# A change to a kernel

A Trainium2 kernel in raw Bass. Each change is traced through the code before it is run; then its result is given, and at the end why.

## The inputs

From the reference program:

~~~python
kernel_name = 'mk_decoder_postln_d1_seqx_r8_61fc00'
~~~

The reference program's inputs, by name, type and shape:

~~~text
x: float32 [4, 256, 256]
ctx_1024: float32 [4, 256, 128]
L0_attn_weight_qkv: float32 [3072, 256]
L0_attn_weight_proj: float32 [256, 2048]
L0_xattn_in_proj_w: float32 [256, 128]
L0_xattn_conv_w: float32 [256, 1, 4]
L0_xattn_conv_b: float32 [256]
L0_xattn_x_proj_w: float32 [40, 256]
L0_xattn_dt_proj_w: float32 [256, 8]
L0_xattn_dt_proj_b: float32 [256]
L0_xattn_A_log: float32 [256, 16]
L0_xattn_D: float32 [256]
L0_ffn_W_up: float32 [256, 256]
L0_ffn_W_down: float32 [256, 256]
L0_ffn_W_gate: float32 [8, 256]
L0_ffn_W_expert: float32 [256, 256]
~~~

## The kernel

This version passes the check below. Parts that the changes do not touch are left out, as marked.

~~~python
from contextlib import ExitStack
import concourse.bass as bass
from concourse import mybir
ALU = mybir.AluOpType
ACT = mybir.ActivationFunctionType
AX = mybir.AxisListType
F32 = mybir.dt.float32
F16 = mybir.dt.float16
BF16 = mybir.dt.bfloat16
I32 = mybir.dt.int32
P = 128
B, S, HID = 4, 256, 256
# ... lines 13 to 15 left out
NG = B * NKV
T = B * S
KT = HID // P
DM, NS, DC, DTR = 128, 16, 4, 8
DT = 256 // P
NE = 8
EPS = 1e-5
PE, ACTE, DVE, POOL = (mybir.EngineType.PE, mybir.EngineType.Activation, mybir.EngineType.DVE, mybir.EngineType.Pool)
LAG = 3
PE_TILE = DT * (NG - 1 - LAG) - 1
TILES = DT * NS
# ... lines 27 to 34 left out
def decoder_kernel(nc, xT, x, wqkvT, wpT, ctxT, inT, conv_w, conv_b, xprojT, dtT, dt_b, A_log, D_skip,
                   upT, downT, gateT, expert, out):
    bc_rows = nc.dram_tensor("bc_rows", (2 * NS, T), F32, kind="Internal").ap()
    with ExitStack() as ctx:
        def sb(name, shape, dt=F32):
            return ctx.enter_context(nc.sbuf_tensor(name, shape, dt))
        def sem(name):
            return ctx.enter_context(nc.semaphore(name))
        xT_f = sb("xT_f", [P, KT, T])
# ... lines 44 to 51 left out
        resid = sb("resid", [P, B * KT, HID])
# ... lines 53 to 74 left out
        a_mat = sb("a_mat", [P, DT, NS])
        d_col = sb("d_col", [P, DT])
        u = sb("u", [P, DT, T])
        dt = sb("dt", [P, DT, T])
        du = sb("du", [P, DT, T])
        y_acc = sb("y_acc", [P, DT, T])
# ... lines 81 to 91 stand in the diff
        rstd = sb("rstd", [P, 2 * B])
        veps = sb("veps", [P, 2 * B])
# ... lines 94 to 99 left out
        top_r = sb("top_r", [P, 2 * B, 1])
        rw = sb("rw", [P, 2 * B, 2])
# ... lines 102 to 107 stand in the diff
        x2T = wq_flat[:, 4096:6144].rearrange("p (k t) -> p k t", k=KT)
        wp_flat = wp_f[:].rearrange("p h n -> p (h n)")
        hidden = wp_flat[:, 0:2048].rearrange("p (k t) -> p k t", k=KT)
        res3 = wp_flat[:, 2048:4096].rearrange("p (t n) -> p t n", n=HID)
        res2 = y_acc[:].rearrange("p j (t n) -> p (j t) n", n=HID)
        y_ps = ctx.enter_context(nc.psum_tensor("y_ps", [P, 4, 512], F32))
        bank = [y_ps[:, n, :] for n in range(4)]
        bank += [ctx.enter_context(nc.psum_tensor(f"bank{n}", [P, 512], F32))[:] for n in range(4, 8)]
        ps_s0 = bank[0][:].rearrange("p (h t) -> p h t", h=QPG)
        ps_s1 = [bank[1 + n][:].rearrange("p (h t) -> p h t", h=2) for n in range(2)]
        ps_proj, ps_o = bank[4], bank[7]
        ps_pt = [bank[5], bank[6]]
        x_loaded, x_rest_loaded = sem("x_loaded"), sem("x_rest_loaded")
# ... lines 121 to 126 stand in the diff
        wq_hi_done, wq_lo_done = sem("wq_hi_done"), sem("wq_lo_done")
        wp_hi_done, wp_lo_done = sem("wp_hi_done"), sem("wp_lo_done")
        in_done, pad_done, conv0_done, conv1_done, u_done = (sem("in_done"), sem("pad_done"), sem("conv0_done"),
# ... lines 130 to 135 stand in the diff
        rsum_ready, probs_ready = sem("rsum_ready"), sem("probs_ready")
# ... lines 137 to 157 stand in the diff
            wq_v = wqkvT.rearrange("(k p) n -> p k n", p=P)
            wp_v = wpT.rearrange("(h p) n -> p h n", p=P)
            sp.dma_start(ctx_sb, ctxT).then_inc(ctx_loaded, 16)
            sp.dma_start(in_w[:], inT).then_inc(ctx_loaded, 16)
            sp.dma_start(xT_f[:, :, 0:S], xT_v[:, :, 0:S]).then_inc(x_loaded, 16)
            sp.dma_start(wqkv_f[:, :, 0:GW], wq_v[:, :, 0:GW]).then_inc(wq0_loaded, 16)
            sp.dma_start(cw[:], conv_w.rearrange("(j p) k -> p j k", p=P)).then_inc(cw_loaded, 16)
            sp.dma_start(wqkv_f[:, :, GW:2 * GW], wq_v[:, :, GW:2 * GW]).then_inc(wq1_loaded, 16)
            sp.dma_start(wp_f[:, 0:QPG, :], wp_v[:, 0:QPG, :]).then_inc(wp0_loaded, 16)
            with nc.allow_non_contiguous_dma(reason="three short columns"):
                sp.dma_start(cb[:], conv_b.rearrange("(j p) -> p j", p=P)).then_inc(scanw_loaded, 16)
                sp.dma_start(dtb[:], dt_b.rearrange("(j p) -> p j", p=P)).then_inc(scanw_loaded, 16)
                sp.dma_start(d_col[:], D_skip.rearrange("(j p) -> p j", p=P)).then_inc(scanw_loaded, 16)
            sp.dma_start(xp_w[:], xprojT.rearrange("(j p) n -> p j n", p=P)).then_inc(scanw_loaded, 16)
            sp.dma_start(dt_w[:], dtT).then_inc(scanw_loaded, 16)
            sp.dma_start(a_mat[:], A_log.rearrange("(j p) n -> p j n", p=P)).then_inc(scanw_loaded, 16)
            sp.dma_start(wqkv_f[:, :, 2 * GW:], wq_v[:, :, 2 * GW:]).then_inc(wq_loaded, 16)
# ... lines 175 to 201 stand in the diff
                sp.dma_start(out_v[b], res3[:, 2 * b:2 * b + 2, :]).then_inc(out_stored, 16)
            sp.wait_ge(out_stored, 16 * B)
        @block.tensor
        def _(pe):
# ... lines 206 to 217 left out
            def q_unit(i, pair):
                b, g = batch_group(i)
                for n in range(2):
                    m = products(ps_qkv(i, pair)[:, n * S:(n + 1) * S], wq(g, (2 * pair + n) * D), xt(b * S, S))
                m.then_inc(qk_ready, 1)
# ... lines 223 to 246 left out
            def transposes(i, h):
                k = 4 * i + h
                pe.wait_ge(probs_ready, k + 1)
                if not (isinstance(k, int) and k < 2):
                    pe.wait_ge(pt_out, k - 1)
                o = ps_pt[h % 2]
                pe.transpose(o[:, 0:P], e_sb[:, h, 0:P], ident[:])
                pe.transpose(o[:, P:2 * P], e_sb[:, h, P:2 * P], ident[:])
                pe.transpose(o[:, 2 * P:3 * P], e_sb[:, h, 2 * P:3 * P], ident[:]).then_inc(pt_ready, 1)
# ... lines 256 to 295 left out
            q_unit(0, 1)
            k_unit(0)
            v_unit(0)
            pe.wait_ge(qkv_out, 3)
            pe.wait_ge(consts_b, 2)
# ... lines 301 to 308 stand in the diff
                pv(i, 0)
# ... lines 310 to 326 stand in the diff
                if not last:
                    pe.wait_ge(qkv_out, 4 * i + 7)
                    pe.wait_ge(exp_done, 4 * i + 4)
                    scores(i + 1)
                    at("v")
# ... lines 332 to 335 left out
            def in_step0(place):
# ... lines 337 to 346 left out
                elif place == "end":
                    pe.wait_ge(xdbl_done, 2)
            def in_step1(place):
                if place == "q01":
# ... lines 351 to 357 stand in the diff
                elif place == "end":
                    pe.wait_ge(dt_out, 2)
                    pe.wait_ge(wq_lo_done, NKV)
# ... lines 361 to 374 stand in the diff
            step(0, at=in_step0)
            step(1, at=in_step1)
            step(2, at=in_step2)
            with loop(PE, 3, NG - 1) as i:
                step(i)
            def add_tile(m):
                j = m % DT
                if m < PE_TILE + DT:
                    pe.wait_ge(exp_done, 4 * NG)
# ... lines 384 to 392 stand in the diff
                for c in range(2):
# ... lines 394 to 400 stand in the diff
                for a in range(2):
                    for j in range(2):
                        m = pe.transpose(bank[4 + b][:, a * HID + j * P:a * HID + (j + 1) * P],
                                         gated[:, 2 * b + j, a * P:(a + 1) * P], ident[:])
                m.then_inc(gT_ready, 1)
            def x2_transposes(b):
# ... lines 407 to 413 stand in the diff
                pe.wait_ge(x2T_ready, b + 1)
                for o in range(2):
                    for k in range(KT):
# ... lines 417 to 449 stand in the diff
                act.wait_ge(in_done, 2 * j + c + 1)
                act.activation(x_pad[:, j, 2 * c:2 * c + 2, DC - 1:],
                               bank[4 + 2 * j + c][:].rearrange("p (b l) -> p b l", b=2), ACT.Copy).then_inc(pad_done, 1)
            def wq_high(g):
                w = slice(g * GW, (g + 1) * GW)
                act.activation(wqkv_hi[:, :, w], wqkv_f[:, :, w], ACT.Copy, scale=W_SCALE).then_inc(wq_hi_done, 1)
            act.wait_ge(x_loaded, 16)
            act.activation(xT_hi[:, :, 0:S], xT_f[:, :, 0:S], ACT.Copy).then_inc(x_hi_done, 1)
# ... lines 458 to 465 left out
            def qk_high(i, unit):
                act.wait_ge(qk_ready, 3 * i + unit + 1)
                o, n = ((q_hi[:, 0:512], 512), (q_hi[:, 512:1024], 512), (k_hi[:], 256))[unit]
                act.activation(o, ps_qkv(i, unit)[:, 0:n], ACT.Copy, scale=QK_OUT).then_inc(qk_hi, 1)
# ... lines 470 to 483 left out
            def o_high(i, pair):
                act.wait_ge(pv_done, 4 * i + 2 * pair + 2)
                if not (isinstance(i, int) and i == 0):
                    act.wait_ge(proj_done, 2 * i + pair - 1)
# ... lines 488 to 494 stand in the diff
            for unit in range(3):
                qk_high(0, unit)
# ... lines 497 to 500 left out
            def step(i, slot, last=False):
                pt_copy(i, 0)
                pt_copy(i, 1)
                if not last:
# ... lines 505 to 514 stand in the diff
                slot("o")
                o_high(i, 1)
                if not last:
                    for h in range(QPG):
                        exps(i + 1, h)
                slot("end")
            def in_step0(slot):
                if slot == "k":
                    act.wait_ge(x_rest_loaded, 16)
                    act.activation(xT_hi[:, :, S:], xT_f[:, :, S:], ACT.Copy).then_inc(x_hi_done, 1)
                    act.wait_ge(scanw_loaded, 16 * 6)
                    act.activation(a_mat[:], a_mat[:], ACT.Exp).then_inc(a_exp, 1)
                if slot == "o":
                    act.wait_ge(conv0_done, DC)
                    act.activation(u[:, 0, :], decay[:, 0, :], ACT.Silu, bias=cb[:, 0:1]).then_inc(u_done, 1)
                    act.wait_ge(conv1_done, 2 * DC - 1)
                    act.activation(u[:, 1, :], decay[:, 1, :], ACT.Silu, bias=cb[:, 1:2]).then_inc(u_done, 1)
# ... lines 532 to 536 left out
            def dt_copy(j, c):
                act.wait_ge(dtp_done, 2 * j + c + 1)
                w = slice(c * 512, (c + 1) * 512)
                act.activation(decay[:, j, w], bank[5 + c][:], ACT.Abs, bias=dtb[:, j:j + 1])
                act.activation(du[:, j, w], bank[5 + c][:], ACT.Relu, bias=dtb[:, j:j + 1]).then_inc(dt_out, 1)
            def soft_exp(j):
                act.wait_ge(dt_out, 2 * j + 2)
                act.activation(decay[:, j, :], decay[:, j, :], ACT.Exp, scale=-1.0).then_inc(sp_exp, 1)
            def soft_log(j):
# ... lines 546 to 571 stand in the diff
            step(1, in_step1)
            step(2, in_step2)
            step(LAG, in_step3)
            with loop(ACTE, LAG + 1, NG - 1) as i:
                step(i, scan_slots(i - LAG))
# ... lines 577 to 591 left out
            for b in range(B):
                act.wait_ge(x1_ready, 2 * b + 2)
                act.activation(z_silu[:, 2 * b:2 * b + 2, :], resid[:, 2 * b:2 * b + 2, :], ACT.Silu).then_inc(z_ready, 1)
# ... lines 595 to 601 stand in the diff
                act.activation(hidden[:, :, b * S:(b + 1) * S], bank[4 + b].rearrange("p (k s) -> p k s", k=KT),
                               ACT.Relu).then_inc(relu_done, 1)
            def route_exps(b):
                act.wait_ge(route, 7 * b + 3)
                act.activation(top_e[:, 2 * b:2 * b + 2, :], top_d[:, 2 * b:2 * b + 2, :], ACT.Exp).then_inc(route_exp, 1)
            def last_norm(b):
                act.wait_ge(shift_done, B + b + 1)
# ... lines 609 to 626 stand in the diff
            dve.tensor_tensor(xT_lo[:, :, 0:S], xT_f[:, :, 0:S], xT_hi[:, :, 0:S], ALU.subtract).then_inc(x_lo_done, 1)
            def wq_low(g):
                dve.wait_ge(wq_hi_done, g + 1)
                w = slice(g * GW, (g + 1) * GW)
                dve.scalar_tensor_tensor(out=wqkv_lo[:, :, w], in0=wqkv_f[:, :, w], scalar=W_SCALE, in1=wqkv_hi[:, :, w],
                                         op0=ALU.mult, op1=ALU.subtract).then_inc(wq_lo_done, 1)
            def wp_low(g):
                dve.wait_ge(wp_hi_done, g + 1)
                w = slice(g * QPG, (g + 1) * QPG)
                dve.scalar_tensor_tensor(out=wp_lo[:, w, :], in0=wp_f[:, w, :], scalar=W_SCALE, in1=wp_hi[:, w, :],
                                         op0=ALU.mult, op1=ALU.subtract).then_inc(wp_lo_done, 1)
# ... lines 638 to 663 left out
            def normalise_probs(i, h):
                dve.wait_ge(exp_done, 4 * i + h + 1)
                dve.reciprocal(rsum[:, h, :], esum[:, h, :]).then_inc(rsum_ready, 1)
                dve.wait_ge(rsum_ready, 4 * i + h + 1)
                dve.tensor_scalar(e_sb[:, h, 0:P], e_sb[:, h, 0:P], rsum[:, h, 0:1], None, ALU.mult)
                dve.tensor_scalar(e_sb[:, h, P:], e_sb[:, h, P:], rsum[:, h, 1:2], None, ALU.mult).then_inc(probs_ready, 1)
            def add_projection(i):
# ... lines 671 to 674 left out
                dve.scalar_tensor_tensor(out=r, in0=ps_proj[:], scalar=Y_OUT, in1=r, op0=ALU.mult,
                                         op1=ALU.add).then_inc(proj_added, 1)
# ... lines 677 to 681 left out
            def scan(n, j):
                m = 2 * n + j
                dve.wait_ge(decay_ready, m + 1)
                dve.wait_ge(drive_ready, m + 1)
                if isinstance(m, int) and m >= PE_TILE + DT:
                    dve.wait_ge(ysum_done, m - DT - PE_TILE + 1)
                else:
                    dve.wait_ge(acc_done, m + 1)
# ... lines 690 to 696 stand in the diff
            conv_tap(0)
            wq_low(0)
# ... lines 699 to 707 left out
            def step(i, slot, last=False):
# ... lines 709 to 720 left out
                if not last:
                    qkv_low(i + 1, 2)
                slot(3)
                o_low(i, 1)
# ... lines 725 to 732 stand in the diff
                dve.tensor_scalar(r, e, 1.0 / 3.0, -0.5, ALU.mult, ALU.add).then_inc(series0, 1)
                dve.wait_ge(series0, 1)
                dve.tensor_tensor(r, r, e, ALU.mult).then_inc(series0, 1)
                dve.wait_ge(series0, 2)
                dve.scalar_tensor_tensor(out=r, in0=r, scalar=1.0, in1=e, op0=ALU.add, op1=ALU.mult).then_inc(series0, 1)
            def softplus(j):
# ... lines 739 to 743 left out
                dve.wait_ge(sp_ln, j + 1)
# ... lines 745 to 751 stand in the diff
                if slot == 1:
                    conv_tap(2)
                    conv_tap(3)
                if slot == 2:
                    wq_low(2)
                    dve.wait_ge(a_exp, 1)
                    dve.tensor_scalar(a_mat[:], a_mat[:], -1.0, None, ALU.mult).then_inc(a_done, 1)
                if slot == 3:
# ... lines 760 to 766 stand in the diff
                if slot == 2:
                    wp_low(3)
            def in_step2(slot):
                if slot == 0:
                    series_of_tile0()
# ... lines 772 to 780 stand in the diff
                        (scan, times_c)[s % 2](*((n - 1, 1) if s < 2 else (n, 0)))
                return slot
            step(0, in_step0)
            step(1, in_step1)
            step(2, in_step2)
# ... lines 786 to 788 left out
            def batch_moments(buf, nth, b):
                n, two = B * nth + b, slice(2 * b, 2 * b + 2)
                for t in (2 * b, 2 * b + 1):
                    dve.bn_stats(stats[:, t, :], buf[:, t, :]).then_inc(st_done, 1)
                dve.wait_ge(st_done, 2 * n + 2)
                for t in (2 * b, 2 * b + 1):
                    dve.bn_aggr(mv[:, t, :], stats[:, t, :]).then_inc(mv_done, 1)
                dve.wait_ge(mv_done, 2 * n + 2)
                dve.tensor_scalar(veps[:, two], mv[:, two, 1], EPS, None, ALU.add).then_inc(veps_done, 1)
            def mean_shift(nth, b):
                two = slice(2 * b, 2 * b + 2)
                dve.wait_ge(rstd_done, B * nth + b + 1)
                dve.scalar_tensor_tensor(out=shift[:, two], in0=mv[:, two, 0], scalar=-1.0, in1=rstd[:, two],
                                         op0=ALU.mult, op1=ALU.mult).then_inc(shift_done, 1)
            def normalise(buf, nth, b, done):
                dve.wait_ge(rstd_done, B * nth + b + 1)
                for t in (2 * b, 2 * b + 1):
                    dve.tensor_scalar(buf[:, t, :], buf[:, t, :], mv[:, t, 0:1], rstd[:, t:t + 1], ALU.subtract,
                                      ALU.mult).then_inc(done, 1)
            def in_last_step(slot):
                scan_slots(NG - 1 - LAG)(slot)
                if slot == 2:
                    batch_moments(resid, 0, 0)
                    batch_moments(resid, 0, 1)
            step(NG - 1, in_last_step, last=True)
            batch_moments(resid, 0, 2)
# ... lines 815 to 821 stand in the diff
                elif m == PE_TILE + 3:
                    add_projection(NG - 1)
                    dve.wait_ge(proj_added, NG)
# ... lines 825 to 853 stand in the diff
                dve.reciprocal(top_r[:, two, :], top_s[:, two, :]).then_inc(route, 1)
                dve.wait_ge(route, n + 5)
                dve.tensor_tensor(rw[:, two, :], top_e[:, two, :], top_r[:, two, :].broadcast_to((P, 2, 2)),
# ... lines 857 to 878 stand in the diff
            pool.memset(mask_f[:], 0.0).then_inc(consts, 1)
# ... lines 880 to 889 left out
            def wq_high(g):
                w = slice(g * GW, (g + 1) * GW)
                pool.tensor_scalar(wqkv_hi[:, :, w], wqkv_f[:, :, w], W_SCALE, 1.0, ALU.mult, ALU.mult).then_inc(wq_hi_done, 1)
            def wp_high(g):
                w = slice(g * QPG, (g + 1) * QPG)
                pool.tensor_scalar(wp_hi[:, w, :], wp_f[:, w, :], W_SCALE, 1.0, ALU.mult, ALU.mult).then_inc(wp_hi_done, 1)
# ... lines 896 to 920 left out
            for k in range(KT):
                pool.tensor_tensor(xT_lo[:, k, S:], xT_f[:, k, S:], xT_hi[:, k, S:], ALU.subtract).then_inc(x_rest_lo, 1)
            pool.wait_ge(scanw_loaded, 16 * 6)
            for j in range(DT):
                pool.wait_ge(u_done, j + 1)
                pool.tensor_scalar(y_acc[:, j, :], u[:, j, :], d_col[:, j:j + 1], 1.0, ALU.mult, ALU.mult).then_inc(acc_done, 1)
# ... lines 927 to 940 stand in the diff
            pool.wait_ge(series1, 1)
            pool.tensor_tensor(r, r, e, ALU.mult).then_inc(series1, 1)
            pool.wait_ge(series1, 2)
# ... lines 944 to 962 stand in the diff
                    if DT * (n + 1) + j == PE_TILE + 4:
                        for b in range(B - 1):
# ... lines 965 to 971 stand in the diff
           L0_xattn_x_proj_w, L0_xattn_dt_proj_w, L0_xattn_dt_proj_b, L0_xattn_A_log, L0_xattn_D, L0_ffn_W_up, L0_ffn_W_down,
# ... lines 973 to 995 left out
~~~

## The check

Each version is built for the chip and then run in the instruction-level simulator with its race detector on. The run must end, and the outputs must be finite and agree with the reference within bounds. A version can fail by a data race, a semaphore race, a deadlock, NaN or inf, wrong values, a read of memory that it has not written, or a refusal by the build. The simulator fills memory that was never written with NaN and refuses most reads of bytes that still belong to an earlier tile. The race detector takes semaphore waits and drains, with what follows from them, as order. Queue order serves between TensorE's matmuls and transposes, except in the row-tile case below; on another engine it does not order a compute instruction's write after an earlier compute instruction's read, whatever the distance. It also counts as data races, when nothing orders them, two engines on one PSUM bank and 32-partition quadrant, reads included; two matmuls from different row tiles of one tiling mode into one bank and quadrant; and two Pool instructions in which different Q7 cores both read or both write the same 16 partitions, the cores being counted from each operand's start partition. A wait on an engine's compute instruction covers its earlier compute instructions. Most reads of SBUF or PSUM bytes last written under another tensor's name are refused, padding included.

## Change 1, to the kernel above

~~~diff
--- before.py
+++ after.py
@@ -81,11 +81,9 @@
         decay = sb("decay", [P, DT, T])
         drive = sb("drive", [P, DT, T])
         h_st = sb("h_st", [P, DT, B * (S + DC - 1)])
-        b_row = sb("b_row", [P, T])
+        b_row = sb("b_row", [P, 2, T])
         c_row = sb("c_row", [P, 2, T])
         xdbl = sb("xdbl", [DTR + 2 * NS, T])
-        up_w = sb("up_w", [P, KT, HID])
-        down_w = sb("down_w", [P, KT, HID])
         exp_w = sb("exp_w", [P, KT, HID + NE])
         stats = sb("stats", [P, 2 * B, 6])
         mv = sb("mv", [P, 2 * B, 2])
@@ -102,6 +100,8 @@
         rw_sum = sb("rw_sum", [P, 2 * B, 1])
         ctx_sb = du[:, 0, :]
         x_pad = h_st[:].rearrange("p j (b l) -> p j b l", b=B)
+        up_w = xT_f[:, :, 0:HID]
+        down_w = xT_f[:, :, HID:2 * HID]
         wq_flat = wqkv_f[:].rearrange("p k n -> p (k n)")
         z_silu = wq_flat[:, 0:2048].rearrange("p (t n) -> p t n", n=HID)
         gated = wq_flat[:, 2048:4096].rearrange("p (t n) -> p t n", n=HID)
@@ -121,6 +121,7 @@
         wq0_loaded, wq1_loaded, wq_loaded = sem("wq0_loaded"), sem("wq1_loaded"), sem("wq_loaded")
         wp0_loaded, wp_loaded = sem("wp0_loaded"), sem("wp_loaded")
         ctx_loaded, cw_loaded, scanw_loaded, late_loaded = sem("ctx_loaded"), sem("cw_loaded"), sem("scanw_loaded"), sem("late_loaded")
+        ffn_loaded = sem("ffn_loaded")
         bc_stored, b_loaded, c_loaded, out_stored = sem("bc_stored"), sem("b_loaded"), sem("c_loaded"), sem("out_stored")
         pad_zeroed, consts, consts_b = sem("pad_zeroed"), sem("consts"), sem("consts_b")
         x_hi_done, x_lo_done, x_rest_lo = sem("x_hi_done"), sem("x_lo_done"), sem("x_rest_lo")
@@ -130,6 +131,7 @@
                                                              sem("conv1_done"), sem("u_done"))
         xp_done, xdbl_done, dtp_done, dt_out = sem("xp_done"), sem("xdbl_done"), sem("dtp_done"), sem("dt_out")
         sp_exp, sp_ln, series0, a_exp, a_done = sem("sp_exp"), sem("sp_ln"), sem("series0"), sem("a_exp"), sem("a_done")
+        zero_done = sem("zero_done")
         series1, dt_log, dt_ready, du_done = sem("series1"), sem("dt_log"), sem("dt_ready"), sem("du_done")
         qk_ready, v_ready, qk_hi, qkv_out = sem("qk_ready"), sem("v_ready"), sem("qk_hi"), sem("qkv_out")
         scores_ready, max_done, exp_done = sem("scores_ready"), sem("max_done"), sem("exp_done")
@@ -137,21 +139,22 @@
         pt_ready, pt_out = sem("pt_ready"), sem("pt_out")
         pv_done, o_hi_done, o_lo_done = sem("pv_done"), sem("o_hi_done"), sem("o_lo_done")
         proj_done, proj_added = sem("proj_done"), sem("proj_added")
-        decay_ready, drive_ready, scan_done, hc_ready, acc_done, ysum_done = (
-            sem("decay_ready"), sem("drive_ready"), sem("scan_done"), sem("hc_ready"), sem("acc_done"), sem("ysum_done"))
+        decay_ready, drive_ready, scan_done, hc_ready, hc_last, acc_done, ysum_done = (
+            sem("decay_ready"), sem("drive_ready"), sem("scan_done"), sem("hc_ready"), sem("hc_last"), sem("acc_done"), sem("ysum_done"))
         st_done, mv_done, veps_done = sem("st_done"), sem("mv_done"), sem("veps_done")
         rstd_done, shift_done = sem("rstd_done"), sem("shift_done")
         x1_ready, z_ready, gated_ready, gT_ready, res2_ready = (sem("x1_ready"), sem("z_ready"), sem("gated_ready"),
                                                                 sem("gT_ready"), sem("res2_ready"))
         x2_ready, x2T_ps, x2T_ready = sem("x2_ready"), sem("x2T_ps"), sem("x2T_ready")
         up_done, relu_done, expert_done, down_done = sem("up_done"), sem("relu_done"), sem("expert_done"), sem("down_done")
-        route, route_exp, mix_done = sem("route"), sem("route_exp"), sem("mix_done")
+        route, route_exp = sem("route"), sem("route_exp")
+        expert_mixed, shared_mixed = sem("expert_mixed"), sem("shared_mixed")
         y_ready, y_last_ready = sem("y_ready"), sem("y_last_ready")
         def ps_qkv(i, unit):
             return bank[3 + unit if isinstance(i, int) and i == 0 else 3]
         block = ctx.enter_context(nc.Block())
-        def loop(engine, start, end):
-            return nc.Fori(start, end, engines=[engine], hint_back_edge=True)
+        def loop(engine, start, end, step=1):
+            return nc.Fori(start, end, step, engines=[engine], hint_back_edge=True)
         @block.sync
         def _(sp):
             xT_v = xT.rearrange("(k p) t -> p k t", p=P)
@@ -175,27 +178,36 @@
             sp.dma_start(wp_f[:, QPG:, :], wp_v[:, QPG:, :]).then_inc(wp_loaded, 16)
             sp.dma_start(xT_f[:, :, S:], xT_v[:, :, S:]).then_inc(x_rest_loaded, 16)
             sp.dma_start(resid[:], x.rearrange("(t p) n -> p t n", p=P)).then_inc(late_loaded, 16)
-            sp.dma_start(up_w[:], upT.rearrange("(k p) n -> p k n", p=P)).then_inc(late_loaded, 16)
-            sp.dma_start(down_w[:], downT.rearrange("(k p) n -> p k n", p=P)).then_inc(late_loaded, 16)
             sp.dma_start(exp_w[:, :, HID:], gateT.rearrange("(k p) n -> p k n", p=P)).then_inc(late_loaded, 16)
             sp.dma_start(exp_w[:, :, 0:HID], expert.rearrange("(k p) n -> p k n", p=P)).then_inc(late_loaded, 16)
+            sp.wait_ge(x_rest_lo, 2)
+            sp.dma_start(up_w, upT.rearrange("(k p) n -> p k n", p=P)).then_inc(ffn_loaded, 16)
+            sp.dma_start(down_w, downT.rearrange("(k p) n -> p k n", p=P)).then_inc(ffn_loaded, 16)
             sp.wait_ge(xdbl_done, 2)
             sp.dma_start(bc_rows, xdbl[DTR:, :]).then_inc(bc_stored, 16)
             sp.wait_ge(bc_stored, 16)
-            sp.dma_start(b_row[:], bc_rows[0:1, :].broadcast_to((P, T))).then_inc(b_loaded, 16)
+            sp.dma_start(b_row[:, 0, :], bc_rows[0:1, :].broadcast_to((P, T))).then_inc(b_loaded, 16)
             sp.dma_start(c_row[:, 0, :], bc_rows[NS:NS + 1, :].broadcast_to((P, T))).then_inc(c_loaded, 16)
+            sp.wait_ge(b_loaded, 16)
+            sp.dma_start(b_row[:, 1, :], bc_rows[1:2, :].broadcast_to((P, T))).then_inc(b_loaded, 16)
             sp.wait_ge(c_loaded, 16)
             sp.dma_start(c_row[:, 1, :], bc_rows[NS + 1:NS + 2, :].broadcast_to((P, T))).then_inc(c_loaded, 16)
-            with sp.Fori(1, NS - 2, 2) as n:
+            looped = NS - 4
+            with sp.Fori(1, looped - 1, 2) as n:
                 for m in range(2):
-                    sp.wait_ge(drive_ready, 2 * n + 2 * m)
-                    sp.dma_start(b_row[:], bc_rows[bass.ds(n + m, 1), :].broadcast_to((P, T))).then_inc(b_loaded, 16)
-                    sp.wait_ge(c_loaded, 16 * n + 16 * (m + 1))
-                    sp.wait_ge(hc_ready, 2 * n + 2 * m)
+                    sp.wait_ge(drive_ready, 2 * n + (2 * m + 1))
+                    sp.dma_start(b_row[:, m, :], bc_rows[bass.ds(n + (1 + m), 1), :].broadcast_to((P, T))
+                                 ).then_inc(b_loaded, 16)
+                    sp.wait_ge(hc_ready, 2 * n + (2 * m + 1))
                     sp.dma_start(c_row[:, m, :], bc_rows[bass.ds(n + (NS + 1 + m), 1), :].broadcast_to((P, T))
                                  ).then_inc(c_loaded, 16)
-            sp.wait_ge(drive_ready, 2 * NS - 2)
-            sp.dma_start(b_row[:], bc_rows[NS - 1:NS, :].broadcast_to((P, T))).then_inc(b_loaded, 16)
+            for s in range(looped, NS):
+                sp.wait_ge(b_loaded, 16 * s)
+                sp.wait_ge(drive_ready, 2 * (s - 1))
+                sp.dma_start(b_row[:, s % 2, :], bc_rows[s:s + 1, :].broadcast_to((P, T))).then_inc(b_loaded, 16)
+                sp.wait_ge(c_loaded, 16 * s)
+                sp.wait_ge(hc_ready, 2 * (s - 1))
+                sp.dma_start(c_row[:, s % 2, :], bc_rows[NS + s:NS + s + 1, :].broadcast_to((P, T))).then_inc(c_loaded, 16)
             out_v = out.rearrange("b (a p) n -> b p a n", p=P)
             for b in range(B):
                 sp.wait_ge(y_ready if b < B - 1 else y_last_ready, 2 * b + 2 if b < B - 1 else 2)
@@ -301,8 +313,10 @@
             scores(0)
             def step(i, last=False, at=lambda place: None):
                 transposes(i, 0)
+                if isinstance(i, int) and i == 0:
+                    pe.wait_ge(qkv_out, 4)
+                transposes(i, 1)
                 pe.wait_ge(qkv_out, 4 * i + 4)
-                transposes(i, 1)
                 at("q01")
                 if not last:
                     q_unit(i + 1, 0)
@@ -310,17 +324,16 @@
                 pv(i, 1)
                 at("pv1")
                 transposes(i, 2)
+                if not last:
+                    pe.wait_ge(qkv_out, 4 * i + 5)
+                    q_unit(i + 1, 1)
                 transposes(i, 3)
-                if not last:
-                    pe.wait_ge(qkv_out, 4 * i + 5)
-                    at("q23")
-                    q_unit(i + 1, 1)
                 at("pr01")
                 project(i, 0)
-                at("k")
                 if not last:
                     pe.wait_ge(qkv_out, 4 * i + 6)
                     k_unit(i + 1)
+                at("pv2")
                 pv(i, 2)
                 pv(i, 3)
                 at("pv3")
@@ -351,7 +364,7 @@
                     pe.wait_ge(wq_lo_done, 3)
                 elif place == "pr01":
                     pe.wait_ge(wp_lo_done, 2)
-                elif place == "k":
+                elif place == "pv2":
                     pe.wait_ge(pt_out, 2 * QPG)
                     dt_proj(0, 0)
                     dt_proj(0, 1)
@@ -361,14 +374,14 @@
                     pe.wait_ge(wp_lo_done, NKV)
                     pe.wait_ge(x_rest_lo, 2)
             def in_step2(place):
-                if place == "k":
+                if place == "pv2":
                     pe.wait_ge(pt_out, 3 * QPG)
                     dt_proj(1, 0)
                     dt_proj(1, 1)
                 elif place == "end":
                     pe.wait_ge(dt_out, 4)
             def in_last_step(place):
-                if place == "k":
+                if place == "pv2":
                     add_tile(PE_TILE)
                 elif place == "pr23":
                     add_tile(PE_TILE + 1)
@@ -384,9 +397,12 @@
                     pe.wait_ge(qkv_out, 4 * NG)
                 pe.wait_ge(hc_ready, m + 1)
                 for c in range(2):
+                    if c == 1 and m == TILES - 1:
+                        pe.wait_ge(hc_last, 1)
                     a = pe.matmul(y_ps[:, 2 * j + c, :], ident[:], h_st[:, j, c * 512:(c + 1) * 512],
                                   start=m < PE_TILE + DT, stop=m >= TILES - DT)
-                a.then_inc(ysum_done, 1)
+                    if c == 1 or m == TILES - 1:
+                        a.then_inc(ysum_done, 1)
             step(NG - 1, last=True, at=in_last_step)
             pe.wait_ge(acc_done, DT + PE_TILE)
             for j in range(DT):
@@ -394,7 +410,8 @@
                     pe.matmul(y_ps[:, 2 * j + c, :], ident[:], y_acc[:, j, c * 512:(c + 1) * 512], start=False, stop=False)
             for m in range(PE_TILE + 2, TILES):
                 add_tile(m)
-            pe.wait_ge(late_loaded, 16 * 5)
+            pe.wait_ge(late_loaded, 16 * 3)
+            pe.wait_ge(ffn_loaded, 32)
             pe.wait_ge(proj_added, NG)
             for b in range(B):
                 pe.wait_ge(gated_ready, b + 1)
@@ -407,7 +424,7 @@
                 pe.wait_ge(x2_ready, 2 * b + 2)
                 for k in range(KT):
                     for a in range(2):
-                        m = pe.transpose(bank[b][:, k * S + a * P:k * S + (a + 1) * P],
+                        m = pe.transpose(bank[4 + b][:, k * S + a * P:k * S + (a + 1) * P],
                                          res2[:, 2 * b + a, k * P:(k + 1) * P], ident[:])
                 m.then_inc(x2T_ps, 1)
             def up(b):
@@ -417,33 +434,28 @@
                         m = pe.matmul(bank[4 + b][:, o * S:(o + 1) * S], up_w[:, k, o * P:(o + 1) * P],
                                       x2T[:, k, b * S:(b + 1) * S], start=k == 0, stop=k == KT - 1)
                 m.then_inc(up_done, 1)
-            def expert_and_down(b):
+            def expert_and_gate(b):
                 for t in (2 * b, 2 * b + 1):
-                    if t < 4:
-                        pe.wait_ge(x2T_ready, t + 1)
-                    else:
-                        pe.wait_ge(mix_done, 4 * ((t - 4) // 2) + t % 2 + 1)
+                    if t >= 4:
+                        pe.wait_ge(expert_mixed, t - 3)
                     for k in range(KT):
                         m = pe.matmul(bank[t % 4][:, 0:HID + NE], x2T[:, k, t * P:(t + 1) * P], exp_w[:, k, :],
                                       start=k == 0, stop=k == KT - 1)
                     m.then_inc(expert_done, 1)
+            def down(b):
                 pe.wait_ge(relu_done, b + 1)
                 for t in (2 * b, 2 * b + 1):
                     for k in range(KT):
                         m = pe.matmul(bank[4 + b][:, (t % 2) * HID:(t % 2 + 1) * HID], hidden[:, k, t * P:(t + 1) * P],
                                       down_w[:, k, :], start=k == 0, stop=k == KT - 1)
                 m.then_inc(down_done, 1)
-            x2_transposes(0)
-            x2_transposes(1)
-            up(0)
-            x2_transposes(2)
-            up(1)
-            x2_transposes(3)
-            up(2)
-            expert_and_down(0)
-            up(3)
-            for b in range(1, B):
-                expert_and_down(b)
+            for b in range(B):
+                x2_transposes(b)
+                up(b)
+                if b:
+                    down(b - 1)
+                expert_and_gate(b)
+            down(B - 1)
         @block.scalar
         def _(act):
             def pad(j, c):
@@ -488,7 +500,10 @@
                 act.activation(o_hi[:, 2 * pair:2 * pair + 2, :].rearrange("p h s -> p (h s)"), ps_o[:],
                                ACT.Copy).then_inc(o_hi_done, 1)
             def scan_decay(n, j):
-                act.wait_ge(scan_done, 2 * n + j + 1)
+                if isinstance(n, int) and n == 0:
+                    act.wait_ge(zero_done, j + 1)
+                else:
+                    act.wait_ge(scan_done, 2 * n + (j - 1))
                 act.activation(decay[:, j, :].rearrange("p (b l) -> p b l", b=B)[:, :, 1:],
                                dt[:, j, :].rearrange("p (b l) -> p b l", b=B)[:, :, 1:], ACT.Exp,
                                scale=a_mat[:, j, bass.ds(n, 1)]).then_inc(decay_ready, 1)
@@ -505,10 +520,10 @@
                     qk_high(i + 1, 0)
                 o_high(i, 0)
                 pt_copy(i, 2)
+                slot("q23")
+                if not last:
+                    qk_high(i + 1, 1)
                 pt_copy(i, 3)
-                if not last:
-                    slot("q23")
-                    qk_high(i + 1, 1)
                 slot("k")
                 if not last:
                     qk_high(i + 1, 2)
@@ -546,26 +561,29 @@
                 act.wait_ge(sp_exp, j + 1)
                 act.activation(dt[:, j, :], decay[:, j, :], ACT.Ln, bias=1.0).then_inc(sp_ln, 1)
             def in_step1(slot):
-                if slot == "k":
+                if slot == "o":
                     dt_copy(0, 0)
                     dt_copy(0, 1)
+            def in_step2(slot):
+                if slot == "q23":
                     soft_exp(0)
-            def in_step2(slot):
                 if slot == "k":
+                    soft_log(0)
+                if slot == "o":
                     dt_copy(1, 0)
                     dt_copy(1, 1)
                     soft_exp(1)
-                if slot == "o":
-                    soft_log(0)
+            def in_step3(slot):
+                if slot == "q23":
+                    act.wait_ge(a_done, 1)
+                    act.wait_ge(dt_ready, 1)
+                    scan_decay(0, 0)
+                if slot == "k":
                     soft_log(1)
                     act.preload_act_table(ACT.Exp)
-            def in_step3(slot):
-                if slot == "k":
-                    act.wait_ge(a_done, 1)
-                    act.wait_ge(dt_ready, 1)
-                if slot == "o":
+                if slot == "end":
                     act.wait_ge(dt_ready, 2)
-                scan_slots(0)(slot)
+                    scan_decay(0, 1)
             def scan_slots(n):
                 return lambda slot: scan_decay(n, "ko".index(slot)) if slot in "ko" else None
             step(0, in_step0)
@@ -595,7 +613,7 @@
             act.preload_act_table(ACT.Exp)
             def x2T_copy(b):
                 act.wait_ge(x2T_ps, b + 1)
-                act.activation(x2T[:, :, b * S:(b + 1) * S], bank[b].rearrange("p (k s) -> p k s", k=KT),
+                act.activation(x2T[:, :, b * S:(b + 1) * S], bank[4 + b].rearrange("p (k s) -> p k s", k=KT),
                                ACT.Copy).then_inc(x2T_ready, 1)
             def relu(b):
                 act.wait_ge(up_done, b + 1)
@@ -609,18 +627,15 @@
                 for t in (2 * b, 2 * b + 1):
                     act.activation(res3[:, t, :], res3[:, t, :], ACT.Identity, bias=shift[:, t:t + 1],
                                    scale=rstd[:, t:t + 1]).then_inc(y_ready, 1)
-            x2T_copy(0)
-            x2T_copy(1)
-            relu(0)
-            x2T_copy(2)
-            relu(1)
-            x2T_copy(3)
-            relu(2)
-            route_exps(0)
-            relu(3)
-            for b in range(1, B):
-                route_exps(b)
-                last_norm(b - 1)
+            for b in range(B):
+                x2T_copy(b)
+                if b:
+                    route_exps(b - 1)
+                relu(b)
+            last_norm(0)
+            last_norm(1)
+            route_exps(B - 1)
+            last_norm(2)
         @block.vector
         def _(dve):
             dve.wait_ge(x_hi_done, 1)
@@ -690,7 +705,7 @@
                 dve.tensor_tensor_scan(h_st[:, j, 0:T], decay[:, j, :], drive[:, j, :], 0.0, ALU.mult,
                                        ALU.add).then_inc(scan_done, 1)
             def times_c(n, j):
-                dve.wait_ge(scan_done, 2 * n + j + 3)
+                dve.wait_ge(scan_done, 2 * n + j + 1)
                 dve.wait_ge(c_loaded, 16 * n + 16)
                 dve.tensor_tensor(h_st[:, j, 0:T], h_st[:, j, 0:T], c_row[:, bass.ds(n & 1, 1), :].rearrange("p a t -> p (a t)"),
                                   ALU.mult).then_inc(hc_ready, 1)
@@ -725,8 +740,8 @@
                 if not last:
                     row_max(i + 1)
                     normalise_probs(i + 1, 0)
+                    normalise_probs(i + 1, 1)
                     v_copy(i + 1)
-                    normalise_probs(i + 1, 1)
             def series_of_tile0():
                 e, r = decay[:, 0, :], drive[:, 0, :]
                 dve.wait_ge(sp_exp, 1)
@@ -745,7 +760,7 @@
                 dve.copy_predicated(dt[:, j, :], small.bitcast(I32), r).then_inc(dt_log, 1)
                 dve.wait_ge(dt_log, 2 * j + 2)
                 dve.tensor_tensor(dt[:, j, :], dt[:, j, :], du[:, j, :], ALU.add).then_inc(dt_ready, 1)
-                dve.memset(decay[:, j, :].rearrange("p (b l) -> p b l", b=B)[:, :, 0:1], 0.0).then_inc(scan_done, 1)
+                dve.memset(decay[:, j, :].rearrange("p (b l) -> p b l", b=B)[:, :, 0:1], 0.0).then_inc(zero_done, 1)
             def in_step0(slot):
                 if slot == 0:
                     wp_low(0)
@@ -760,7 +775,7 @@
                     wp_low(1)
             def in_step1(slot):
                 if slot == 0:
-                    dve.wait_ge(late_loaded, 16 * 5)
+                    dve.wait_ge(late_loaded, 16 * 3)
                     wq_low(3)
                 if slot == 1:
                     wp_low(2)
@@ -772,9 +787,9 @@
                 if slot == 3:
                     softplus(0)
             def in_step3(slot):
-                if slot == 1:
+                scan_slots(0)(slot)
+                if slot == 3:
                     softplus(1)
-                scan_slots(0)(slot)
             def scan_slots(n):
                 def slot(s):
                     if s >= 2 or not (isinstance(n, int) and n == 0):
@@ -815,7 +830,8 @@
             for m in range(PE_TILE + 2, TILES):
                 n, j = divmod(m, DT)
                 scan(n, j)
-                times_c(n, j)
+                if m < TILES - 1:
+                    times_c(n, j)
                 if m == PE_TILE + 2:
                     for b in range(B - 1):
                         mean_shift(0, b)
@@ -825,29 +841,33 @@
                     batch_moments(resid, 0, B - 1)
                 elif m == PE_TILE + 4:
                     mean_shift(0, B - 1)
-            dve.wait_ge(ysum_done, TILES - PE_TILE)
+            dve.wait_ge(scan_done, TILES)
+            dve.wait_ge(c_loaded, 16 * NS)
+            for c in range(2):
+                w = slice(c * 512, (c + 1) * 512)
+                dve.tensor_tensor(h_st[:, DT - 1, w], h_st[:, DT - 1, w], c_row[:, (NS - 1) % 2, w],
+                                  ALU.mult).then_inc(hc_last if c else hc_ready, 1)
             gate_in = y_ps[:].rearrange("p (j c) (b l) -> p (c b) j l", j=DT, b=2)
             for b in range(B):
                 dve.wait_ge(z_ready, b + 1)
+                dve.wait_ge(ysum_done, TILES - PE_TILE + b // 2)
                 dve.tensor_tensor(gated[:, 2 * b:2 * b + 2, :], gate_in[:, b, :, :], z_silu[:, 2 * b:2 * b + 2, :],
                                   ALU.mult).then_inc(gated_ready, 1)
             dve.wait_ge(x1_ready, 2 * B)
-            for b in range(B):
+            def second_residual(b):
+                dve.wait_ge(gT_ready, b + 1)
+                dve.tensor_tensor(res2[:, 2 * b:2 * b + 2, :], bank[4 + b].rearrange("p (a n) -> p a n", a=2),
+                                  resid[:, 2 * b:2 * b + 2, :], ALU.add).then_inc(res2_ready, 1)
+            def gates(b):
                 two = slice(2 * b, 2 * b + 2)
-                dve.wait_ge(gT_ready, b + 1)
-                dve.tensor_tensor(res2[:, two, :], bank[4 + b].rearrange("p (a n) -> p a n", a=2),
-                                  resid[:, two, :], ALU.add).then_inc(res2_ready, 1)
-                dve.wait_ge(res2_ready, b + 1)
-                batch_moments(res2, 1, b)
-                normalise(res2, 1, b, x2_ready)
-            for b in range(B):
-                n, two = 7 * b, slice(2 * b, 2 * b + 2)
                 for t in (2 * b, 2 * b + 1):
                     dve.wait_ge(expert_done, t + 1)
                     dve.max(top[:, t, :], bank[t % 4][:, HID:HID + NE]).then_inc(route, 1)
-                dve.wait_ge(route, n + 2)
+                dve.wait_ge(route, 7 * b + 2)
                 dve.tensor_tensor(top_d[:, two, :], top[:, two, 0:2], top[:, two, 0:1].broadcast_to((P, 2, 2)),
                                   ALU.subtract).then_inc(route, 1)
+            def routing_weights(b):
+                n, two = 7 * b, slice(2 * b, 2 * b + 2)
                 dve.wait_ge(route_exp, b + 1)
                 dve.tensor_tensor(top_s[:, two, :], top_e[:, two, 0:1], top_e[:, two, 1:2], ALU.add).then_inc(route, 1)
                 dve.wait_ge(route, n + 4)
@@ -857,22 +877,48 @@
                                   ALU.mult).then_inc(route, 1)
                 dve.wait_ge(route, n + 6)
                 dve.tensor_tensor(rw_sum[:, two, :], rw[:, two, 0:1], rw[:, two, 1:2], ALU.add).then_inc(route, 1)
-                dve.wait_ge(route, n + 7)
+            def mix_expert(b):
+                dve.wait_ge(route, 7 * b + 7)
                 dve.wait_ge(x2_ready, 2 * b + 2)
                 for t in (2 * b, 2 * b + 1):
                     dve.scalar_tensor_tensor(out=res3[:, t, :], in0=bank[t % 4][:, 0:HID], scalar=rw_sum[:, t, :],
-                                             in1=res2[:, t, :], op0=ALU.mult, op1=ALU.add).then_inc(mix_done, 1)
+                                             in1=res2[:, t, :], op0=ALU.mult, op1=ALU.add).then_inc(expert_mixed, 1)
+            def mix_shared(b):
                 dve.wait_ge(down_done, b + 1)
-                dve.wait_ge(mix_done, 4 * b + 2)
-                for t in (2 * b, 2 * b + 1):
-                    dve.tensor_tensor(res3[:, t, :], bank[4 + b][:, (t % 2) * HID:(t % 2 + 1) * HID], res3[:, t, :],
-                                      ALU.add).then_inc(mix_done, 1)
-                dve.wait_ge(mix_done, 4 * b + 4)
+                dve.wait_ge(expert_mixed, 2 * b + 2)
+                r = res3[:, 2 * b:2 * b + 2, :].rearrange("p a n -> p (a n)")
+                dve.tensor_tensor(r, bank[4 + b], r, ALU.add).then_inc(shared_mixed, 1)
+            def last_moments(b):
+                dve.wait_ge(shared_mixed, b + 1)
                 batch_moments(res3, 2, b)
+            second_residual(0)
+            for b in range(B):
+                dve.wait_ge(res2_ready, b + 1)
+                batch_moments(res2, 1, b)
                 if b < B - 1:
-                    mean_shift(2, b)
-                else:
-                    normalise(res3, 2, b, y_last_ready)
+                    second_residual(b + 1)
+                normalise(res2, 1, b, x2_ready)
+                if b == B - 1:
+                    last_moments(0)
+                if b:
+                    gates(b - 1)
+                    if b == B - 1:
+                        mean_shift(2, 0)
+                    routing_weights(b - 1)
+                    mix_expert(b - 1)
+                if b > 1:
+                    mix_shared(b - 2)
+            last_moments(1)
+            mix_shared(2)
+            mean_shift(2, 1)
+            last_moments(2)
+            gates(3)
+            mean_shift(2, 2)
+            routing_weights(3)
+            mix_expert(3)
+            mix_shared(3)
+            last_moments(3)
+            normalise(res3, 2, 3, y_last_ready)
         @block.gpsimd
         def _(pool):
             pool.memset(x_pad[:, :, :, 0:DC - 1], 0.0).then_inc(pad_zeroed, 1)
@@ -927,14 +973,20 @@
             def dt_u(j):
                 pool.wait_ge(dt_ready, j + 1)
                 pool.tensor_tensor(du[:, j, :], dt[:, j, :], u[:, j, :], ALU.mult).then_inc(du_done, 1)
-            def drive_in(n, j):
+            def drive_in(n, j, half):
                 pool.wait_ge(b_loaded, 16 * n + 16)
-                pool.wait_ge(scan_done, 2 * n + j + 1)
-                pool.tensor_tensor(drive[:, j, :], du[:, j, :], b_row[:], ALU.mult).then_inc(drive_ready, 1)
+                if isinstance(n, int) and n == 0:
+                    pool.wait_ge(zero_done, j + 1)
+                else:
+                    pool.wait_ge(scan_done, 2 * n + (j - 1))
+                pool.tensor_tensor(drive[:, j, :], du[:, j, :], b_row[:, half, :], ALU.mult).then_inc(drive_ready, 1)
             def accumulate(n, j):
                 pool.wait_ge(hc_ready, 2 * n + j + 1)
                 pool.wait_ge(acc_done, 2 * n + j + 1)
                 pool.tensor_tensor(y_acc[:, j, :], y_acc[:, j, :], h_st[:, j, 0:T], ALU.add).then_inc(acc_done, 1)
+            dt_u(0)
+            pool.wait_ge(du_done, 1)
+            drive_in(0, 0, 0)
             e, r = decay[:, 1, :], drive[:, 1, :]
             pool.wait_ge(sp_exp, 2)
             pool.tensor_scalar(r, e, 1.0 / 3.0, -0.5, ALU.mult, ALU.add).then_inc(series1, 1)
@@ -944,19 +996,23 @@
             pool.tensor_scalar(r, r, 1.0, 1.0, ALU.mult, ALU.add).then_inc(series1, 1)
             pool.wait_ge(series1, 3)
             pool.tensor_tensor(r, r, e, ALU.mult).then_inc(series1, 1)
-            for j in range(DT):
-                dt_u(j)
-                pool.wait_ge(du_done, j + 1)
-                drive_in(0, j)
+            dt_u(1)
+            pool.wait_ge(du_done, 2)
+            drive_in(0, 1, 0)
             def inverse_std(nth, b):
                 n, two = B * nth + b, slice(2 * b, 2 * b + 2)
                 pool.wait_ge(veps_done, n + 1)
                 pool.tensor_tensor(rstd[:, two], veps[:, two], mhalf[:, two], ALU.pow).then_inc(rstd_done, 1)
             last = PE_TILE // DT
-            with loop(POOL, 0, last) as n:
+            with loop(POOL, 0, last // 2 * 2, 2) as n:
+                for m in range(2):
+                    for j in range(DT):
+                        accumulate(n + m, j)
+                        drive_in(n + m + 1, j, (m + 1) % 2)
+            for n in range(last // 2 * 2, last):
                 for j in range(DT):
                     accumulate(n, j)
-                    drive_in(n + 1, j)
+                    drive_in(n + 1, j, (n + 1) % 2)
             accumulate(last, 0)
             for n in range(last, NS - 1):
                 for j in range(DT):
@@ -965,7 +1021,7 @@
                             inverse_std(0, b)
                     elif DT * (n + 1) + j == PE_TILE + 6:
                         inverse_std(0, B - 1)
-                    drive_in(n + 1, j)
+                    drive_in(n + 1, j, (n + 1) % 2)
             for b in range(B, 3 * B):
                 inverse_std(*divmod(b, B))
 def kernel(x, ctx_1024, L0_attn_weight_qkv, L0_attn_weight_proj, L0_xattn_in_proj_w, L0_xattn_conv_w, L0_xattn_conv_b,
~~~

### Trace

1. Hunks in order.
- Buffers: `b_row` becomes `[P, 2, T]`; `up_w` and `down_w` become views of `xT_f` columns 0:256 and 256:512. New semaphores are `ffn_loaded`, `zero_done`, `hc_last`, `expert_mixed` and `shared_mixed`; `mix_done` goes.
- SP: late loads drop from five to three, the FFN loads wait on `x_rest_lo`, and B and C rows are double buffered.
- PE: the `qkv_out` wait moves after `transposes(i, 1)`; `q_unit(i+1, 1)` moves before `transposes(i, 3)`; places "q23" and "k" go and "pv2" arrives; the last tile increments `ysum_done` twice; the x2 transposes use banks 4 to 7; the FFN is reordered.
- ACT: softplus pieces move; `scan_decay` waits change; the FFN order changes.
- DVE: `times_c` count, `softplus(1)` in slot 3, halved last product, interleaved tail.
- Pool: `dt_u(0)` and `drive_in(0,0)` move before series1; the loop steps by 2.

2. Space. `b_row` adds 4096 B per partition; `up_w` and `down_w` each free 2·256·4 = 2048 B. The sum is unchanged.

3. Could the FFN load overwrite `xT_f` before its readers finish? Columns 256 and up are read by ACT's second high copy and Pool's two `xT_lo` subtracts; Pool reads `xT_hi`, and SP waits `x_rest_lo` 2. Pool's own wait on the high copy is in left-out lines. Columns 0:256 are read by ACT and by DVE's first subtract. ACT's second high copy follows `pt_copy(0, ·)`, hence PE work on Q/K/V built from `xT_lo`, so the DVE read is upstream. Readers later use the same name `xT_f`, after `ffn_loaded` 32. `late_loaded` at 48 matches three loads.

4. B and C rows. Loop n = 1, 3, 5, 7, 9.
- n=1, m=0: `drive_ready` 3 means `drive_in(0,0)`, `(0,1)` and `(1,0)` are done. Slot 0 is free, and `drive_in(1,0)` waited `b_loaded` 32, so no earlier load is outstanding. Row 2 goes to slot 0.
- m=1: `drive_ready` 5, row 3 to slot 1.
- n=5: thresholds 11 and 13, rows 6 and 7.
- n=9, m=1: row 11. The tail starts at s=12 with `b_loaded` 192, which is twelve loads, and `drive_ready` 22, the end of drive row 10. At s=15 it needs 28.

The C row uses `hc_ready` with the same numbers; `times_c(n, ·)` waited `c_loaded` 16n+16. Neither counter has two loads in flight, so the waits are not ambiguous.

5. `scan_done` loses the two memset increments. `scan(n-1, j)` is increment 2(n-1)+j+1 = 2n+j-1, exactly the new wait in `scan_decay` and `drive_in`. `times_c` waits 2n+j+1. For n=0 `zero_done` is j+1. In the register loops n is at least 1 for ACT, and Pool uses n+m+1.

6. Pool halves. With NKV = 4, NG = 16, `PE_TILE` = 23 and `last` = 11. The stepped loop covers n = 0..9, with row n+m+1 in half (m+1)%2, right for even n. The remainder is n=10, half 1 for row 11. `accumulate(11, 0)` makes 23 tiles, so `acc_done` reaches 25, PE's `DT + PE_TILE`.

7. Softplus movement. ACT runs `soft_exp(0)` at step 2 "q23" while DVE's `series_of_tile0` waits `sp_exp` in slot 0 of step 2. Is that a cycle? ACT first needs `pt_copy(2, 2)`, so PE's `transposes(2, 2)`, so `probs_ready` 11 from DVE. No wait on `qkv_out` 4i+5 precedes that transpose. Whether `normalise_probs(2, 2)` stands before `slot(0)` is in lines 709 to 720, left out; not settled.

8. Other early readiness. `soft_log(0)` at "k" feeds `softplus(0)` in slot 3. Pool's `dt_u(0)` then runs; `drive_in(0,0)` overwrites `drive[:, 0]`, which DVE read as r, but waits `zero_done` 1, a later DVE instruction that covers it. Step 3: `scan_decay(0,0)` at "q23", scan in slot 2, product in slot 3, then `softplus(1)` needing `sp_ln` 2 from ACT "k" and series1 from Pool. `scan_decay(0,1)` at "end" follows `dt_ready` 2, and `scan(0,1)` is slot 0 of step 4. No printed cycle. The buffer behind `small` is left out; if it lay in `h_st[:, 0]` it would now meet the first product.

9. dt projection banks. PE writes banks 5 and 6 at "pv2" after `pt_out` 8 (12 in step 2). ACT reads them at "o", and PE's "end" waits `dt_out` 2 (4) before the next transposes. `k_unit` precedes "pv2", so ACT's `qk_high(i+1, 2)` cannot block it. Places "q23" and "k" are unused in the printed PE callbacks; lines 337 to 346 are not visible.

10. Attention order. For i ≥ 1, `ps_qkv` is bank 3, and `q_unit(i+1,0)` still follows `qkv_out` 4i+4. `transposes(i,1)` uses bank 6. At i=0 an added wait on `qkv_out` 4 is kept ahead of it. `q_unit(i+1,1)` waits 4i+5, and ACT's high copy moves to match.

11. Last tile. `times_c` skips m=31; the halves give `hc_ready` 32 and `hc_last` 1. `ysum_done` has 8 single increments (tiles 23..30) plus two, 10 in all. Gates wait 9 for b=0,1 (banks 0 and 2) and 10 for b=2,3 (banks 1 and 3). PE may still write bank 3 while DVE reads 0 and 2: different banks, which the Trainium skill's PSUM page allows.

12. Bank reuse in the FFN. Bank 4+b runs gT, `second_residual(b)`, x2 transpose after `x2_ready` 2b+2, ACT copy, `up` after `x2T_ready`, relu, `down` after `relu_done`, `mix_shared`. Each handover has a wait. Banks 0..3 are free after `gated_ready` 4; t=4 waits `expert_mixed` 1, t=7 waits 4, after both the max and the mix of t-4.

13. Tail cycles. DVE b=1: `normalise(1)` precedes `routing_weights(0)`, which needs ACT `route_exps(0)` after `x2T_copy(1)`; satisfied. b=2: `gates(1)` needs `expert_done` 4, before PE's third transposes. b=3: `gates(2)` needs `expert_done` 6, after `down(1)`, which needs relu(1), earlier on ACT. `route_exps(3)` follows `last_norm(1)`, needing `shift_done` 6, and `mean_shift(2,1)` precedes `routing_weights(3)`. `route` counts remain seven per batch, in batch order.

14. Reused small buffers. Third-norm `mv` writes follow second-norm reads on DVE, where queue order is not enough. `last_moments(b)` waits `shared_mixed`, after `mix_expert(b)` waited `x2_ready` 2b+2, so the reads have completed. `veps` reuse is covered by `rstd_done`. Moments run n = 8..11 in order, matching Pool's loop.

15. Forecast: a pass. The riskiest new access is PE's and DVE's overlap in `y_ps`, closed by `TILES - PE_TILE + b // 2`. The remaining risk is the step 2 wait and `small`, both resting on unseen lines; a deadlock would be the first failure there.

Verdict before the run: it passes the check (chance of passing: 76 in 100).

### Result

The version passed the check.

## Why change 1 passed

A near version deadlocked:

~~~text
DeadlockException: Deadlock detected!
simulate(): machine quiescent with 6 timeline(s) still parked — deadlock:
  Core 0: DVE waits for an instruction of its own.
  The program has branches, so an instruction said to be still to come may never run.
  Core 0: DVE is stuck at I-1887 (EventSemaphore, just before kernel.py:706): scan_done (Sem162) is 2 and must be >= 3. DVE I-1897 (Memset, kernel.py:759) would add 1, but comes 6 instructions after this wait, on the same engine; 11 more instructions would add to it.
[cut]
~~~

From that version to this one (the hunks that bear on the fault; one other is left out):

~~~diff
--- before.py
+++ after.py
@@ -132,4 +132,5 @@
         xp_done, xdbl_done, dtp_done, dt_out = sem("xp_done"), sem("xdbl_done"), sem("dtp_done"), sem("dt_out")
         sp_exp, sp_ln, series0, a_exp, a_done = sem("sp_exp"), sem("sp_ln"), sem("series0"), sem("a_exp"), sem("a_done")
+        zero_done = sem("zero_done")
         series1, dt_log, dt_ready, du_done = sem("series1"), sem("dt_log"), sem("dt_ready"), sem("du_done")
         qk_ready, v_ready, qk_hi, qkv_out = sem("qk_ready"), sem("v_ready"), sem("qk_hi"), sem("qkv_out")
@@ -500,5 +501,8 @@
                                ACT.Copy).then_inc(o_hi_done, 1)
             def scan_decay(n, j):
-                act.wait_ge(scan_done, 2 * n + j + 1)
+                if isinstance(n, int) and n == 0:
+                    act.wait_ge(zero_done, j + 1)
+                else:
+                    act.wait_ge(scan_done, 2 * n + (j - 1))
                 act.activation(decay[:, j, :].rearrange("p (b l) -> p b l", b=B)[:, :, 1:],
                                dt[:, j, :].rearrange("p (b l) -> p b l", b=B)[:, :, 1:], ACT.Exp,
@@ -702,5 +706,5 @@
                                        ALU.add).then_inc(scan_done, 1)
             def times_c(n, j):
-                dve.wait_ge(scan_done, 2 * n + j + 3)
+                dve.wait_ge(scan_done, 2 * n + j + 1)
                 dve.wait_ge(c_loaded, 16 * n + 16)
                 dve.tensor_tensor(h_st[:, j, 0:T], h_st[:, j, 0:T], c_row[:, bass.ds(n & 1, 1), :].rearrange("p a t -> p (a t)"),
@@ -757,5 +761,5 @@
                 dve.wait_ge(dt_log, 2 * j + 2)
                 dve.tensor_tensor(dt[:, j, :], dt[:, j, :], du[:, j, :], ALU.add).then_inc(dt_ready, 1)
-                dve.memset(decay[:, j, :].rearrange("p (b l) -> p b l", b=B)[:, :, 0:1], 0.0).then_inc(scan_done, 1)
+                dve.memset(decay[:, j, :].rearrange("p (b l) -> p b l", b=B)[:, :, 0:1], 0.0).then_inc(zero_done, 1)
             def in_step0(slot):
                 if slot == 0:
@@ -972,5 +976,8 @@
             def drive_in(n, j, half):
                 pool.wait_ge(b_loaded, 16 * n + 16)
-                pool.wait_ge(scan_done, 2 * n + j + 1)
+                if isinstance(n, int) and n == 0:
+                    pool.wait_ge(zero_done, j + 1)
+                else:
+                    pool.wait_ge(scan_done, 2 * n + (j - 1))
                 pool.tensor_tensor(drive[:, j, :], du[:, j, :], b_row[:, half, :], ALU.mult).then_inc(drive_ready, 1)
             def accumulate(n, j):
~~~

The riskiest place is step 3, where the change lets the first product run before tile 1's softplus ends. In `in_step3`, `scan_slots(0)(slot)` now stands before `softplus(1)`, so on DVE's queue the order is `scan(0, 0)` in slot 2, `times_c(0, 0)` in slot 3, then `softplus(1)` with its memset.

The near version still counted both memsets in `scan_done`. Its `times_c(0, 0)` waited for 2·0+0+3 = 3. Before it came only tile 0's memset and `scan(0, 0)`, which make 2. The third increment was tile 1's memset, later on the same engine. The message says this: `scan_done` "is 2 and must be >= 3", with Memset I-1897 "6 instructions after this wait, on the same engine".

In the passing version both memsets increment `zero_done`, so `scan_done` counts scans alone and `times_c` waits for `2 * n + j + 1`, which is 1 here. `scan_decay` and `drive_in` wait on `zero_done` for row 0 and on `2 * n + (j - 1)` after it.

The kernel before the change kept the old count safe by calling `softplus(1)` in slot 1, ahead of the first product. The deciding rule comes from the code and the message: a wait cannot be met by an increment behind it on its own in-order queue.

On a chip. No chip run of this version is shown, and a pass in the simulator leaves that open.

The trace in hindsight. The forecast was right. Step 5 decided it with the new count, and step 8 with the order "product in slot 3, then `softplus(1)`"; together they close the near version's deadlock, though neither says that the old count would hang there. The pass settles, for the simulator, step 7's doubt about `series_of_tile0` and step 8's about `small`; both rested on left-out lines, as did Pool's wait in step 3. The access that step 15 calls riskiest, in `y_ps`, is sound, but the near run did not test it.

To carry over. When work is moved past instructions that increment a shared counter, recount for each wait on that counter only the increments that can come before it, above all those on the waiting engine's own queue.
